# A change to a kernel

A Trainium2 kernel in raw Bass. Each change is traced through the code before it is run; then its result is given, and at the end why.

## The inputs

The reference program's inputs, by name, type and shape:

~~~text
x: float32 [8, 512, 512]
ctx_2048: float32 [8, 512, 1024]
mask_BxS2_fk1: float32 [8, 512]
L0_attn_pos: float32 [1023, 1, 512]
L0_attn_in_proj_weight: float32 [1536, 512]
L0_attn_in_proj_bias: float32 [1536]
L0_attn_pos_proj_weight: float32 [512, 512]
L0_attn_pos_proj_bias: float32 [512]
L0_attn_out_proj_weight: float32 [512, 512]
L0_attn_out_proj_bias: float32 [512]
L0_attn_r_w_bias: float32 [16, 32]
L0_attn_r_r_bias: float32 [16, 32]
L0_xattn_W_src: float32 [1024, 1024]
L0_xattn_b_src: float32 [1024]
L0_xattn_W_tgt: float32 [512, 512]
L0_xattn_b_tgt: float32 [512]
L0_xattn_W_out: float32 [512, 1024]
L0_xattn_b_out: float32 [512]
L0_ffn_w1: float32 [2048, 512]
L0_ffn_b1: float32 [2048]
L0_ffn_w2: float32 [512, 2048]
L0_ffn_b2: float32 [512]
~~~

## The kernel

This version passes the check below. Parts that the changes do not touch are left out, as marked.

~~~python
from contextlib import ExitStack
import concourse.bass as bass
from concourse import mybir
F32 = mybir.dt.float32
F16 = mybir.dt.float16
F8 = mybir.dt.float8e4
ALU = mybir.AluOpType
ACT = mybir.ActivationFunctionType
AX = mybir.AxisListType
P = 128
E = 512
KT = E // P
T = 8
B = 512
NB = B // P
# ... lines 16 to 19 left out
NBATCH = 8
H2, D2 = 8, 64
DV = D2 + 1
FF = 2048
FT = FF // P
WS = 64.0
# ... lines 26 to 31 left out
class Sems:
    def __init__(self, nc, ctx):
        self.nc, self.ctx = nc, ctx
    def __call__(self, name):
        return self.ctx.enter_context(self.nc.semaphore(name))
# ... lines 37 to 42 stand in the diff
    pool.tensor_tensor(vs[:, :], mv[:, 1:2], w.consts[:, 1:2], ALU.add).then_inc(done, 1)
    pool.wait_ge(done, at + 1)
    pool.tensor_tensor(out[:, 0:1], vs[:, :], w.consts[:, 0:1], ALU.pow).then_inc(done, 1)
# ... lines 46 to 49 left out
def identity(nc, pool, ident, made):
    pool.memset(ident[:, :], 0.0).then_inc(made, 1)
    pool.wait_ge(made, 1)
    pool.affine_select(out=ident[:, :], in_=ident[:, :], compare_op=ALU.not_equal, fill=1.0, base=0,
                       pattern=[[-1, P]], channel_multiplier=1).then_inc(made, 1)
def scale_rows(act, raw, step):
    act.activation(raw, raw, ACT.Copy, scale=WS).then_inc(step, 1)
def negated_high_rows(dve, rows, raw, step):
    dve.tensor_scalar(rows, raw, -1.0, None, ALU.mult).then_inc(step, 1)
def split_rows(dve, rows, raw, ident, step):
    dve.scalar_tensor_tensor(out=rows, in0=rows, scalar=ident[0:2, 1:2], in1=raw, op0=ALU.mult,
                             op1=ALU.add).then_inc(step, 1)
def prepare_a(nc, ctx, d, w):
    sb = lambda name, shape, dt: ctx.enter_context(nc.sbuf_tensor(name, shape, dt))
    sem = Sems(nc, ctx)
# ... lines 65 to 75 left out
    trb = [ctx.enter_context(nc.psum_tensor(f"pa_tr{i}", [P, 512], F32)) for i in range(4)]
# ... lines 77 to 79 left out
    made, zeroed, scaled = sem("a_made"), sem("a_zeroed"), sem("a_scaled")
    loaded = {n: sem(f"a_ld_{n}") for n in ("win0", "win1", "win2", "wo", "wp", "ws", "small")}
    tr_filled, tr_hi, tr_lo = sem("a_tr_filled"), sem("a_tr_hi"), sem("a_tr_lo")
    pos_filled, pos_ready, pb_ready = sem("a_pos_filled"), sem("a_pos_ready"), sem("a_pb_ready")
    g_filled, g_hi, g_lo, step = sem("a_g_filled"), sem("a_g_hi"), sem("a_g_lo"), sem("a_step")
# ... lines 85 to 92 left out
    with nc.Block() as block:
        @block.sync
        def _(sp):
# ... lines 96 to 102 left out
            for t in range(2):
                sp.dma_start(w.xn[t][:, :], d.x[t, 0:P, :]).then_inc(w.xn_ld[t], 16)
        @block.scalar
        def _(act):
# ... lines 107 to 117 left out
            for n, (name, _, hi, lo) in enumerate(jobs):
                if n == POS_AT:
                    act.wait_ge(pos_filled, 1)
                    act.activation(posT[:, :, :], posb[:, 0:KT * R].rearrange("p (k r) -> p k r", k=KT),
                                   ACT.Copy).then_inc(pos_ready, 1)
                if n == POS_AT + 2:
                    act.wait_ge(step, 3)
                    scale_rows(act, raw[:, 0:BG], scaled)
                if n == G_AT:
                    for i in range(2):
                        act.wait_ge(g_filled, i + 1)
                        act.activation(w.gT[0][:, 2 * i:2 * i + 2, :, :],
                                       gb[i][:, :].rearrange("p (k h r) -> p k h r", k=2, h=H1), ACT.Copy,
                                       scale=WS).then_inc(g_hi, 1)
                act.wait_ge(tr_filled, n + 1)
                src = trb[n % 4][:, :].rearrange("p (k o) -> p k o", k=4)
                act.activation(hi, src, ACT.Copy, scale=1.0 if lo is None else WS).then_inc(tr_hi, 1)
        @block.gpsimd
        def _(pool):
            identity(nc, pool, w.ident, made)
            pool.memset(w.ones[:, :], 1.0).then_inc(made, 1)
# ... lines 139 to 143 left out
        def _(pe):
# ... lines 145 to 168 left out
            pe.wait_ge(made, 2)
            seen = set()
            for n, (name, src, _, lo) in enumerate(jobs):
# ... lines 172 to 180 left out
                for k in range(4):
                    mm = pe.transpose(trb[n % 4][:, k * P:(k + 1) * P], src[:, k * P:(k + 1) * P], w.ident[:, :])
                mm.then_inc(tr_filled, 1)
        @block.vector
        def _(dve):
            def biases_and_projected_positions():
                dve.wait_ge(loaded["small"], 16 * 12)
                dve.wait_ge(zeroed, 2)
                for q in range(2):
                    dve.tensor_tensor(bqr2[:, :, q], bcols[:, 1, :], bcols[:, 2, :], ALU.add).then_inc(step, 1)
                dve.tensor_tensor(raw[:, 0:E], raw[:, 0:E], rww[:, :], ALU.add).then_inc(step, 1)
# ... lines 192 to 197 left out
                dve.wait_ge(step, 3)
                dve.sem_inc(pb_ready, 1)
            def position_weights():
                dve.wait_ge(g_filled, 3)
                dve.tensor_scalar(raw[:, BG:NROW], g0b[0:2, 0:256], WS, None, ALU.mult).then_inc(step, 1)
                for n in range(2):
                    dve.wait_ge(g_hi, n + 1)
                    dve.scalar_tensor_tensor(
                        out=w.gT[1][:, 2 * n:2 * n + 2, :, :].rearrange("p k h r -> p (k h r)"), in0=gb[n][:, :],
                        scalar=WS, in1=w.gT[0][:, 2 * n:2 * n + 2, :, :].rearrange("p k h r -> p (k h r)"),
                        op0=ALU.mult, op1=ALU.subtract).then_inc(g_lo, 1)
                dve.wait_ge(step, 6)
                negated_high_rows(dve, w.rows[:, BG:NROW], raw[:, BG:NROW], step)
                dve.wait_ge(step, 7)
                split_rows(dve, w.rows[:, BG:NROW], raw[:, BG:NROW], w.ident, step)
            for n, (name, _, hi, lo) in enumerate(jobs):
                if n == POS_AT:
                    biases_and_projected_positions()
                if n == POS_AT + 4:
                    dve.wait_ge(scaled, 1)
                    negated_high_rows(dve, w.rows[:, 0:BG], raw[:, 0:BG], step)
                if n == POS_AT + 8:
                    dve.wait_ge(step, 4)
                    split_rows(dve, w.rows[:, 0:BG], raw[:, 0:BG], w.ident, step)
# ... lines 222 to 224 left out
                src = trb[n % 4][:, :].rearrange("p (k o) -> p k o", k=4)
                if lo is None:
                    dve.sem_inc(tr_lo, 1)
                else:
                    dve.scalar_tensor_tensor(out=lo, in0=src, scalar=WS, in1=hi, op0=ALU.mult,
                                             op1=ALU.subtract).then_inc(tr_lo, 1)
def phase_a(nc, ctx, d, w):
    sb = lambda name, shape, dt: ctx.enter_context(nc.sbuf_tensor(name, shape, dt))
    sem = Sems(nc, ctx)
    pair = lambda name, shape: [sb(f"{name}_{x}", shape, F16) for x in ("hi", "lo")]
    q, k = w.q, w.k
    v = sb("v", [P, T, E], F32)
    bd = sb("bd", [P, T, H1, T], F32)
    pr = sb("pr", [P, T, H1, T], F32)
    prod = sb("prod", [P, T, E], F32)
    mx = sb("mx", [P, T, H1], F32)
    xT = pair("xT", [P, T, KT, P])
# ... lines 242 to 254 left out
    bank = lambda name: ctx.enter_context(nc.psum_tensor(name, [P, 512], F32))
    st_b, xt_b, ct_b = bank("st_b"), bank("xt_b"), bank("ct_b")
    pj_b = [bank(f"pj_b{i}") for i in range(2)]
    sm_b = [bank(f"sm_b{i}") for i in range(2)]
    om_b = bank("om_b")
    names = ("st_filled", "st_hi", "st_lo", "xt_filled", "xt_hi", "xt_lo", "ct_filled", "ct_hi", "ct_lo",
             "pj_filled", "pj_copied", "sm_filled", "sm_hi", "sm_lo", "om_filled", "om_used", "sc_prod", "sc_done",
             "av_prod", "av_done", "probs", "exped", "ln_stats", "ln_mv", "ln_rstd", "ln_done",
             "mk_scaled")
# ... lines 264 to 271 stand in the diff
    m_in = d.mask.rearrange("b (hs st p) -> b hs p st", hs=2, p=P)
    x_in = d.x.rearrange("t (nb p) e -> nb t p e", p=P)
    x1_o = w.x1_d.rearrange("t (nb p) e -> nb t p e", p=P)
    QUARTERS = 8 * NBATCH
    def slots(b, phase):
        for t in range(T):
            off = t + (8 if phase == "AV" else 0)
            yield t, 16 * b + off, off
    def has_transposes(b, off):
        return not (isinstance(b, int) and 16 * b + off + 4 >= QUARTERS)
    def bank4(bank):
        return bank[:, :].rearrange("p (j c) -> p j c", j=4)
    def cT_part(z, off):
        return cT[(off // 4) % 2][z][:, 4 * (off % 2):4 * (off % 2) + 4, (off % 4) // 2 * P:((off % 4) // 2 + 1) * P]
    with nc.Block() as block:
        @block.sync
        def _(sp):
            def load_context(b, off):
                wait_from(sp, s["st_filled"], 16 * b + off - 1)
                stand_alone(sp, alone["sp"])
                sp.dma_start(cn[off % 2][:, :], ctx_q[2 * b + off // 8, (off % 8) // 4, (off % 4) // 2, :,
                                                      off % 2, :]).then_inc(cn_ld[off % 2], 16)
            def load_mask(b, off):
# ... lines 295 to 298 left out
                with nc.allow_non_contiguous_dma(reason="a mask as a column"):
                    sp.dma_start(mk[(off // 4) % 2][:, :], m_in[2 * b + off // 8, (off % 8) // 4]).then_inc(
                        mk_ld[(off // 4) % 2], 16)
            def load_x(b, t):
                wait_from(sp, s["xt_filled"], 8 * b + t - 1)
                stand_alone(sp, alone["sp"])
                sp.dma_start(xn[t % 2][:, :], x_in[b, t]).then_inc(xn_ld[t % 2], 16)
            def store_stage(b, off):
# ... lines 307 to 310 left out
                for z in range(2):
                    if c < 2:
                        dst = kt_out[batch, z, :, 2 * c:2 * c + 2, hs * 256:(hs + 1) * 256]
                        src = stage[off % 2][z][:, :].rearrange("p (o s) -> p o s", o=2)
                    else:
                        dst = v_out[batch, z, 2 * hs + c - 2]
                        src = stage[off % 2][z][:, :]
                    sp.dma_start(dst, src).then_inc(st_out[off % 2], 16)
            def load_residual(b, t):
                sp.wait_ge(s["om_used"], 8 * b + max(t, 1))
                stand_alone(sp, alone["sp"])
                sp.dma_start(xres[t % 2][:, :], x_in[b, t]).then_inc(xres_ld[t % 2], 16)
            def store_x1(b, t):
                sp.wait_ge(s["ln_done"], 8 * b + t + 1)
                stand_alone(sp, alone["sp"])
                sp.dma_start(x1_o[b, t], x1[t % 2][:, :]).then_inc(x1_out[t % 2], 16)
            def s_phase(b, tail):
                for t, _, off in slots(b, "S"):
# ... lines 329 to 335 left out
                    if t < T - 1:
                        store_stage(b, off)
            def load_x_next(b, t):
                if not (isinstance(b, int) and b == NB - 1):
                    load_x(b + 1, t)
            def av_phase(b):
                load_x_next(b, 0)
                store_stage(b, T - 1)
                for t, _, off in slots(b, "AV"):
                    if has_transposes(b, off + 1):
                        load_context(b, off + 5)
                    if t < T - 1:
# ... lines 348 to 355 left out
            for i in range(2):
                sp.sem_inc(x1_out[i], 16)
# ... lines 358 to 360 left out
            for t in range(2, T):
# ... lines 362 to 365 left out
            with sp.Fori(0, NB - 1) as b:
                av_phase(b)
                s_phase(b + 1, True)
            if w.b_ld is not None:
                sp.wait_ge(s["sc_done"], 8 * NB)
                sp.dma_start(w.wt_n, d.tgt_w.rearrange("(o p) k -> p o k", p=P)).then_inc(w.b_ld["wt"], 16)
                sp.dma_start(w.wx_n, d.xout_w.rearrange("(o p) k -> p o k", p=P)).then_inc(w.b_ld["wx"], 16)
            av_phase(NB - 1)
# ... lines 374 to 382 stand in the diff
                i = (off // 4) % 2
                wait_from(pool, s["sm_lo"], 16 * b + off - 4)
                pool.wait_ge(mk_ld[i], 16 * (2 * b + off // 8 + 1))
# ... lines 386 to 404 left out
            with pool.Fori(0, NB - 1) as b:
                av_phase(b)
                s_phase(b + 1, True)
            av_phase(NB - 1)
            for t in (6, 7):
                norm_factors(NB - 1, t)
        @block.tensor
        def _(pe):
            def context_transposes(b, off):
                wait_from(pe, s["st_lo"], 16 * b + off)
                pe.wait_ge(cn_ld[off % 2], 16 * (8 * b + off // 2 + 1))
# ... lines 416 to 418 left out
            def x_transposes(b, t):
                wait_from(pe, s["xt_lo"], 8 * b + t)
                pe.wait_ge(xn_ld[t % 2], 16 * (4 * b + t // 2 + 1))
                for j in range(KT):
                    mm = pe.transpose(xt_b[:, j * P:(j + 1) * P], xn[t % 2][:, j * P:(j + 1) * P], w.ident[:, :])
# ... lines 424 to 440 left out
            def queries_keys(b, t):
# ... lines 442 to 445 left out
                rel = slice(T - 1 - t, 2 * T - 1 - t)
# ... lines 447 to 523 left out
        def _(act):
            def context_hi(b, off):
                act.wait_ge(s["st_filled"], 16 * b + off + 1)
                act.activation(cT_part(0, off), bank4(st_b), ACT.Copy).then_inc(s["st_hi"], 1)
            def x_hi(b, t):
                act.wait_ge(s["xt_filled"], 8 * b + t + 1)
                act.activation(xT[0][:, t, :, :], bank4(xt_b), ACT.Copy).then_inc(s["xt_hi"], 1)
            def context1_hi(b, t):
                act.wait_ge(s["ct_filled"], 8 * b + t + 1)
                act.activation(c1T[0][:, :, :], bank4(ct_b), ACT.Copy).then_inc(s["ct_hi"], 1)
            def copy_projection(b, c, t, dst, free):
                wait_from(act, *free)
                act.wait_ge(s["pj_filled"], 32 * b + c + 1)
                src = pj_b[c % 2]
                src = src[:, 0:P].rearrange("p (h r) -> p h r", h=H1) if dst is bd else src[:, :]
                act.activation(dst[:, t], src, ACT.Copy, scale=1.0 / WS).then_inc(s["pj_copied"], 1)
# ... lines 540 to 547 left out
            def stage_hi(b, off):
                n = 16 * b + off
                act.wait_ge(s["sm_filled"], n + 1)
                wait_from(act, st_out[off % 2], 32 * (8 * b + off // 2))
# ... lines 552 to 609 left out
        def _(dve):
            def low(dst, bank, hi, done, count, out):
                dve.wait_ge(done, count)
                dve.tensor_tensor(dst, bank, hi, ALU.subtract).then_inc(out, 1)
# ... lines 614 to 619 left out
            def stage_lo(b, off):
                scale = mks[(off // 4) % 2][:, off % 4 - 2:off % 4 - 1] if off % 4 >= 2 else 1.0 / WS
                hi, lo = stage[off % 2]
# ... lines 623 to 672 left out
            def residual_and_moments(b, t):
                n, i = 8 * b + t, t % 2
                dve.wait_ge(s["om_filled"], n + 1)
                dve.wait_ge(xres_ld[i], 16 * (4 * b + t // 2 + 1))
                dve.wait_ge(x1_out[i], 16 * (4 * b + t // 2 + 1))
# ... lines 678 to 695 left out
            def av_phase(b):
                last = isinstance(b, int) and b == NB - 1
# ... lines 698 to 717 left out
            for t in range(T):
# ... lines 719 to 722 left out
            with dve.Fori(0, NB - 1) as b:
                av_phase(b)
                s_phase(b + 1, True)
            av_phase(NB - 1)
            context1_lo(NB - 1, 7)
            for t in (6, 7):
                residual_and_moments(NB - 1, t)
def phase_b(nc, ctx, d, w):
    sb = lambda name, shape, dt: ctx.enter_context(nc.sbuf_tensor(name, shape, dt))
    sem = Sems(nc, ctx)
    pair = lambda name, shape: [sb(f"{name}_{x}", shape, F16) for x in ("hi", "lo")]
    wtT, wxT, w1T = pair("wtT", [P, KT, E]), pair("wxT", [P, 2 * KT, E]), pair("w1T", [P, KT, FF])
    w2T = sb("w2T", [P, FT, E], F8)
    rows_b = sb("rows_b", [2, E], F16)
    b2q = sb("b2q", [1, E], F16)
    b1, bt = sb("b1", [P, FT], F32), sb("bt", [P, 4], F32)
# ... lines 739 to 744 left out
    q1 = sb("q1", [P, H2, B], F16)
    q2 = sb("q2", [P, H2, B], F16)
    k2 = sb("k2", [P, H2, B], F16)
    k1 = sb("k1", [P, H2, B], F16)
    v_hi, v_lo = sb("v_hi", [P, 4, H2, DV], F16), sb("v_lo", [P, 4, E], F16)
    mz = sb("mz", [P, 8, DV], F16)
# ... lines 751 to 760 left out
    hq = sb("hq", [P, FT, B], F8)
    w1_n = [z[:, 2 * i:2 * i + 2, :].rearrange("p a b -> p (a b)").bitcast(F32) for z in x2T for i in range(2)]
    w2_n = [hq[:, 4 * i:4 * i + 4, :].rearrange("p a b -> p (a b)").bitcast(F32) for i in range(4)]
# ... lines 764 to 769 left out
    bank = lambda name: ctx.enter_context(nc.psum_tensor(name, [P, 512], F32))
    st_b = [bank(f"b_st{i}") for i in range(2)]
    sx_b = [bank(f"b_sx{i}") for i in range(2)]
    ff_b = [bank(f"b_ff{i}") for i in range(2)]
    av_b, mr_b = bank("b_av"), bank("b_mr")
    tq_b, om_b = [*st_b, mr_b, av_b], [*sx_b, *ff_b]
    names = ("xt_filled", "xt_hi", "xt_lo", "q_filled", "q_masked", "q_hi", "q_lo", "m_made", "sx_filled", "sx_max",
             "negm", "mr_filled", "mr_copied", "st_filled", "st_exp", "p_hi", "p_lo", "av_filled", "o_rden",
# ... lines 778 to 784 stand in the diff
    xr_ld = [sem(f"B_xr_ld{i}") for i in range(4)]
    out_st = [sem(f"B_out_st{i}") for i in range(4)]
    w1_ld, w2_ld = ([sem(f"B_{n}_ld{i}") for i in range(4)] for n in ("w1", "w2"))
    alone = {e: sem(f"B_alone_{e}") for e in ("sp", "dve", "pe", "act")}
    x1_in = w.x1_d.rearrange("b (tt p) e -> b p tt e", p=P)
    k_in = w.kT_d.rearrange("b z (h d) s -> b z d h s", h=H2)
# ... lines 791 to 793 left out
    col = lambda z, i: z[:, :, i * P:(i + 1) * P]
    bank4 = lambda z: z[:, :].rearrange("p (j c) -> p j c", j=4)
    jobs = [(w.wt_n[:, o_, :], col(wtT[0], o_), col(wtT[1], o_)) for o_ in range(4)]
# ... lines 797 to 803 stand in the diff
            def load_heads(b, first):
                if not first:
# ... lines 806 to 808 left out
                with nc.allow_non_contiguous_dma(reason="a mask as a column"):
                    sp.dma_start(mcol[:, :], m_col[b]).then_inc(s["m_ld"], 16)
                sp.dma_start(k1[0:D2, :, :], k_in[b, 0]).then_inc(s["k_ld"], 16)
                sp.dma_start(k1[D2:2 * D2, :, :], k_in[b, 1]).then_inc(s["k_ld"], 16)
                sp.dma_start(k2[0:D2, :, :], k_in[b, 0]).then_inc(s["k_ld"], 16)
                if not first:
                    sp.wait_ge(s["av_filled"], 8 * b)
                    stand_alone(sp, alone["sp"])
                for st in range(4):
                    sp.dma_start(v_hi[:, st, :, 0:D2], v_in[b, 0][:, st, :].rearrange("p (h d) -> p h d", h=H2)
                                 ).then_inc(s["v_ld"], 16)
                sp.dma_start(v_lo[:, :, :], v_in[b, 1]).then_inc(s["v_ld"], 16)
            def load_x1(b, first):
                if not first:
# ... lines 823 to 825 left out
            def load_residual(b, tt, first):
                if not first:
# ... lines 828 to 830 left out
            def queries(b, g):
                sp.wait_ge(s["q_lo"], 4 * b + 2 * g + 2)
                stand_alone(sp, alone["sp"])
                for a in range(2):
                    rows, tiles = slice(a * D2, (a + 1) * D2), slice(2 * g, 2 * g + 2)
                    heads = slice(4 * g + a, 4 * g + 4, 2)
                    for dst in (q1[0:D2, heads, :], q1[D2:2 * D2, heads, :]):
                        sp.dma_start(dst, qn[0][rows, tiles, :]).then_inc(qs_ld[g], 16)
                    sp.dma_start(q2[0:D2, heads, :], qn[1][rows, tiles, :]).then_inc(qs_ld[g], 16)
# ... lines 840 to 843 left out
            def load_weights(n):
                if n >= 4:
                    sp.wait_ge(s["w1_filled"], n - 3)
                sp.dma_start(w1_n[n % 4], d.w1[n * P:(n + 1) * P, :]).then_inc(w1_ld[n % 4], 16)
                if n >= 4:
# ... lines 849 to 856 stand in the diff
            for n in range(4):
                load_weights(n)
            load_x1(1, False)
            sp.wait_ge(s["wq_filled"], 4)
            for tt in range(4):
                load_residual(0, tt, True)
            for n in range(4, FT):
                load_weights(n)
            load_heads(1, False)
            with sp.Fori(0, NBATCH - 2) as b:
                for g in range(2):
                    queries(b + 1, g)
# ... lines 869 to 874 left out
            last = NBATCH - 1
            for g in range(2):
                queries(last, g)
# ... lines 878 to 882 left out
                store(last, tt)
            for tt in range(4):
# ... lines 885 to 897 stand in the diff
                    for tt in range(4):
                        pool.wait_ge(s[l + "_mv"], 4 * b + tt + 1)
# ... lines 900 to 902 left out
        def _(pe):
            def transposes(bank, src, done):
                for j in range(4):
                    mm = pe.transpose(bank[:, j * P:(j + 1) * P], src[:, j * P:(j + 1) * P], w.ident[:, :])
                mm.then_inc(done, 1)
            def products(out, operands, bias, done, start=True):
                for n, (a, c) in enumerate(operands):
                    end = bias is None and done is not None and n == len(operands) - 1
                    mm = pe.matmul(out, a, c, start=(start and n == 0), stop=end)
                if bias is not None:
                    mm = pe.matmul(out, bias[0], bias[1], start=False, stop=True)
                if done is not None:
                    mm.then_inc(done, 1)
            def x1_transposes(b, first):
                pe.wait_ge(s["x_ld"], 16 * (b + 1))
                for tt in range(4):
                    if not first:
                        pe.wait_ge(s["ot_lo"], 4 * (b - 1) + tt + 1)
                    transposes(tq_b[tt], x1n[:, tt, :], s["xt_filled"])
            def queries(b, i):
                if i == 0:
                    pe.wait_ge(s["xt_lo"], 4 * b + 4)
                products(tq_b[i][:, :], [t for j in range(KT) for t in terms([col(z, i)[:, j] for z in wtT],
                                                                             [z[:, j, :] for z in x1T])],
                         None, s["q_filled"])
            def scores(b, h, half):
                for tt in (2 * half, 2 * half + 1):
                    if h or tt >= 2:
                        pe.wait_ge(s["sx_max"], 32 * b + 4 * h + tt - 1)
                    pe.matmul(sx_b[tt % 2][:, :], q1[:, h, tt * P:(tt + 1) * P], k1[:, h, :], start=True,
                              stop=True).then_inc(s["sx_filled"], 1)
            def maximum_row(b, h):
                pe.wait_ge(s["negm"], 8 * b + h + 1)
                for tt in range(4):
                    mm = pe.matmul(mr_b[0:DV, tt * P:(tt + 1) * P], mz[:, 4 * (h % 2) + tt, :], ident16[:, :],
                                   start=True, stop=True)
                mm.then_inc(s["mr_filled"], 1)
            def transposed_scores(b, h, half):
                for st in (2 * half, 2 * half + 1):
# ... lines 942 to 947 left out
                    pe.matmul(st_b[st % 2][:, :], k2[:, h, keys], q2[:, h, :], start=False,
                              stop=True).then_inc(s["st_filled"], 1)
            def values(b, h):
# ... lines 951 to 953 left out
                hi, lo = ph
                for tt in range(4):
                    dst = av_b[:, tt * DV:(tt + 1) * DV]
                    rows = slice(tt * P, (tt + 1) * P)
                    for st in range(4):
                        pe.matmul(dst, hi[:, st, rows], v_hi[:, st, h, :], start=(st == 0), stop=False)
                        pe.matmul(dst[:, 0:D2], hi[:, st, rows], v_lo[:, st, h * D2:(h + 1) * D2], start=False,
                                  stop=False)
# ... lines 962 to 971 stand in the diff
                    return weight_transposes(f)
                if f == 0:
                    pe.wait_ge(s["x2t_lo"], 4 * b + 4)
                if f >= 2:
                    pe.wait_ge(s["relu"], 16 * b + f - 1)
                products(ff_b[f % 2][:, :], [t for j in range(KT) for t in terms([col(z, f)[:, j] for z in w1T],
                                                                                 [z[:, j, :] for z in x2T])],
                         None, s["f1_filled"])
            def feed_forward2(b, tt):
                if b is None:
                    return
                if tt == 0:
                    pe.wait_ge(s["relu"], 16 * b + 16)
# ... lines 985 to 987 left out
                    stand_alone(pe, alone["pe"])
                products(ff_b[tt % 2][:, :], [(col(hq, tt)[:, f], w2T[:, f, :]) for f in range(FT)],
# ... lines 990 to 1000 stand in the diff
                    if h + 1 == H2 // 2:
                        pe.wait_ge(qs_ld[1], 96 * (b + 1))
                    if h + 1 < H2:
                        scores(b, h + 1, 0)
                    transposed_scores(b, h, 0)
                    if h == 1:
                        pe.wait_ge(s["v_ld"], 80 * (b + 1))
                    if h:
# ... lines 1009 to 1021 stand in the diff
                feed_forward2(ff, 2)
                feed_forward2(ff, 3)
                pe.wait_ge(s["o_norm"], 8 * b + 8)
                for tt in range(4):
                    transposes(tq_b[tt], o[:, tt, :], s["ot_filled"])
                for tt in range(4):
                    if tt >= 2:
# ... lines 1029 to 1035 stand in the diff
            def output_rest(b):
                pe.wait_ge(s["ot_lo"], 4 * b + 4)
                for tt in range(4):
# ... lines 1039 to 1044 stand in the diff
                    transposes(om_b[tt], x2[:, tt, :], s["x2t_filled"])
            for n, (src, _, _) in enumerate(jobs):
                if n in (0, 4):
                    pe.wait_ge(w.b_ld["wx" if n else "wt"], 16)
                if n >= 4:
                    pe.wait_ge(s["wq_lo"], n - 3)
# ... lines 1051 to 1068 stand in the diff
            x2_transposes(last)
            for f in range(FT):
                feed_forward1(last, f)
# ... lines 1072 to 1074 left out
        def _(act):
            def hi(dst, src, filled, count, done, scale=1.0):
                act.wait_ge(filled, count)
                act.activation(dst, src, ACT.Copy, scale=scale).then_inc(done, 1)
            def maximum_row(b, h):
                act.wait_ge(s["mr_filled"], 8 * b + h + 1)
                act.activation(q2[D2:DV, h, :], mr_b[D2:DV, :], ACT.Copy).then_inc(s["mr_copied"], 1)
            def normalize(l, b, tt):
                act.wait_ge(s[l + "_rstd"], 4 * (4 * b + tt) + 4)
                f = rstd[tt + (4 if l == "l3" else 0)]
# ... lines 1085 to 1093 stand in the diff
                act.wait_ge(s["f1_filled"], 16 * b + f + 1)
                stand_alone(act, alone["act"])
                act.activation(hq[:, f, :], ff_b[f % 2][:, :], ACT.Relu, bias=b1[:, f:f + 1], scale=1.0 / WS,
                               saturate=False).then_inc(s["relu"], 1)
            def exponentials(b, h, half):
                for st in (2 * half, 2 * half + 1):
# ... lines 1100 to 1102 left out
                    act.activation(pf[:, st, :], st_b[st % 2][:, :], ACT.Exp, bias=mbias[:, st:st + 1],
                                   scale=D2 ** -0.5).then_inc(s["st_exp"], 1)
            def exponentials_high(b, h, half):
# ... lines 1106 to 1108 left out
                hi(ph[0][:, part, :], pf[:, part, :], s["st_exp"], 32 * b + 4 * h + 2 * half + 2, s["p_hi"])
            def x1_hi(b):
                for tt in range(4):
                    hi(col(x1T[0], tt), bank4(tq_b[tt]), s["xt_filled"], 4 * b + tt + 1, s["xt_hi"])
            def queries_hi(b, i):
# ... lines 1114 to 1132 stand in the diff
                for tt in range(4):
                    hi(col(oT[0], tt), bank4(tq_b[tt]), s["ot_filled"], 4 * b + tt + 1, s["ot_hi"])
                if ff is not None:
                    normalize("l3", ff, 2)
                    normalize("l3", ff, 3)
            def x2_hi(b):
                for tt in range(4):
                    hi(col(x2T[0], tt), bank4(om_b[tt]), s["x2t_filled"], 4 * b + tt + 1, s["x2t_hi"])
            for z in range(2):
                act.dma_start(raw[z:z + 1, :], d.xout_b.rearrange("(a n) -> a n", a=1)).then_inc(s["rows_ld"], 16)
            act.dma_start(b2_n[:, :], d.b2.rearrange("(a n) -> a n", a=1)).then_inc(s["rows_ld"], 16)
            with nc.allow_non_contiguous_dma(reason="a bias as a column"):
                act.dma_start(b1[:, :], d.b1.rearrange("(o p) -> p o", p=P)).then_inc(s["cols_ld"], 16)
                act.dma_start(bt[:, :], d.tgt_b.rearrange("(o p) -> p o", p=P)).then_inc(s["cols_ld"], 16)
            for n, (_, high, _) in enumerate(jobs):
                hi(high, bank4(om_b[n % 4]), s["wq_filled"], n + 1, s["wq_hi"], WS)
            x1_hi(0)
# ... lines 1150 to 1156 stand in the diff
                for tt in range(3):
                    normalize("l2", b, tt)
# ... lines 1159 to 1166 stand in the diff
            for tt in range(4):
                normalize("l2", last, tt)
            x2_hi(last)
            for f in range(FT):
                relu(last, f)
# ... lines 1172 to 1174 left out
        def _(dve):
            def low(dst, bank, hi, done, count, out):
                dve.wait_ge(done, count)
                dve.tensor_tensor(dst, bank, hi, ALU.subtract).then_inc(out, 1)
            def weights_low(dst, bank, hi, done, count, out):
                dve.wait_ge(done, count)
                dve.scalar_tensor_tensor(out=dst, in0=bank4(bank), scalar=WS, in1=hi, op0=ALU.mult,
# ... lines 1182 to 1188 stand in the diff
                stand_alone(dve, alone["dve"])
                dve.bn_aggr(mv[i][:, :], stats[i % 4][:, :]).then_inc(s[l + "_mv"], 1)
            def masks(b):
# ... lines 1192 to 1196 left out
                dve.tensor_scalar(mrow[:, :], mrow[:, :], 1.0 / WS, None, ALU.mult).then_inc(s["m_made"], 1)
            def queries_masked(b, i):
                if i == 0:
                    dve.wait_ge(s["m_made"], 3 * b + 3)
                dve.wait_ge(s["q_filled"], 4 * b + i + 1)
                if i >= 2:
                    dve.wait_ge(s["q_lo"], 4 * b + i - 1)
                dve.scalar_tensor_tensor(out=qf[i % 2][:, :], in0=tq_b[i][:, :], scalar=bt[:, i:i + 1],
                                         in1=mrow[:, :], op0=ALU.add, op1=ALU.mult).then_inc(s["q_masked"], 1)
            def queries_low(b, i):
                low(qn[1][:, i, :], qf[i % 2][:, :], qn[0][:, i, :], s["q_hi"], 4 * b + i + 1, s["q_lo"])
            def maximum(b, h, half):
                for tt in (2 * half, 2 * half + 1):
                    dve.wait_ge(s["sx_filled"], 32 * b + 4 * h + tt + 1)
                    if h or tt:
                        dve.wait_ge(s["sx_max"], 32 * b + 4 * h + tt)
                    stand_alone(dve, alone["dve"])
                    dve.tensor_tensor_reduce(junk[:, :], sx_b[tt % 2][:, :], mneg[:, :], 1.0, NEG, ALU.add, ALU.max,
                                             mx[:, h % 2, tt:tt + 1]).then_inc(s["sx_max"], 1)
                if half:
                    dve.wait_ge(s["sx_max"], 32 * b + 4 * h + 4)
                    dve.tensor_scalar(mz[:, 4 * (h % 2):4 * (h % 2) + 4, D2], mx[:, h % 2, :], -1.0, None,
                                      ALU.mult).then_inc(s["negm"], 1)
# ... lines 1220 to 1223 left out
            def normalized(b, h):
                av = av_b[:, 0:4 * DV].rearrange("p (t c) -> p t c", t=4)
                dve.wait_ge(s["av_filled"], 8 * b + h + 1)
                dve.reciprocal(rden[:, h % 2, :], av[:, :, D2]).then_inc(s["o_rden"], 1)
                dve.wait_ge(s["o_rden"], 8 * b + h + 1)
                dve.tensor_tensor(o[:, :, h * D2:(h + 1) * D2], av[:, :, 0:D2],
                                  rden[:, h % 2, :].unsqueeze(2).to_broadcast([P, 4, D2]),
                                  ALU.mult).then_inc(s["o_norm"], 1)
            def feed_forward_sum(b, tt):
                if b is None:
# ... lines 1234 to 1238 left out
                dve.tensor_copy(f16o[i][:, :], ff_b[i][:, :]).then_inc(s["f2_used"], 1)
                dve.wait_ge(s["f2_used"], n + 1)
                dve.tensor_tensor(x2[:, tt, :], f16o[i][:, :], x2[:, tt, :], ALU.add).then_inc(s["f2_sum"], 1)
                dve.wait_ge(s["f2_sum"], n + 1)
# ... lines 1243 to 1251 stand in the diff
                    if h:
                        normalized(b, h - 1)
# ... lines 1254 to 1264 stand in the diff
                feed_forward_sum(ff, 2)
# ... lines 1266 to 1271 stand in the diff
            def residual(b, tt):
                n = 4 * b + tt
                dve.wait_ge(s["om_filled"], n + 1)
                dve.wait_ge(xr_ld[tt], 16 * (b + 1))
                dve.scalar_tensor_tensor(out=x2[:, tt, :], in0=om_b[tt][:, :], scalar=1.0 / WS,
                                         in1=x2[:, tt, :], op0=ALU.mult, op1=ALU.add).then_inc(s["om_used"], 1)
                dve.wait_ge(s["om_used"], n + 1)
                moments("l2", x2[:, tt, :], n, tt)
# ... lines 1280 to 1285 stand in the diff
            dve.tensor_scalar(bt[:, :], bt[:, :], WS, None, ALU.mult).then_inc(s["step"], 1)
            dve.wait_ge(s["rows_ld"], 16 * 3)
            dve.tensor_copy(b2q[:, :], b2_n[:, :]).then_inc(s["step"], 1)
            dve.tensor_scalar(raw[:, :], raw[:, :], WS, None, ALU.mult).then_inc(s["step"], 1)
            dve.wait_ge(s["step"], 3)
            negated_high_rows(dve, rows_b[:, :], raw[:, :], s["step"])
            dve.wait_ge(s["step"], 4)
# ... lines 1293 to 1319 stand in the diff
                residual(last, tt)
            x2_low(last)
# ... lines 1322 to 1325 left out
def decoder_layer(nc, d, stop_after=None):
    w = Names()
    w.x1_d = nc.dram_tensor("x1_scratch", [T, B, E], F32).ap() if stop_after is None else d.x1_d
    w.kT_d = nc.dram_tensor("kT_scratch", [NBATCH, 2, E, B], F16).ap() if stop_after is None else d.kT_d
    w.v_d = nc.dram_tensor("v_scratch", [NBATCH, 2, B, E], F16).ap() if stop_after is None else d.v_d
    with ExitStack() as both:
        keep = lambda ctx, name, shape, dt: ctx.enter_context(nc.sbuf_tensor(name, shape, dt))
        pair = lambda ctx, name, shape: [keep(ctx, f"{name}_{x}", shape, F16) for x in ("hi", "lo")]
        w.ident = keep(both, "ident", [P, P], F32)
        w.ones = keep(both, "ones", [P, 256], F16)
        w.consts = keep(both, "consts", [P, 5], F32)
        w.q = keep(both, "q", [P, T, E], F32)
# ... lines 1338 to 1343 stand in the diff
            w.woT = pair(a, "woT", [P, KT, E])
            w.wsT = pair(a, "wsT", [P, CT, 2 * E])
            w.gT = pair(a, "gT", [P, KT, H1, R])
            w.rows = keep(a, "rows", [2, NROW], F16)
            w.xn = [keep(a, f"xn{i}", [P, E], F32) for i in range(2)]
            w.xn_ld = [Sems(nc, a)(f"A_xn_ld{i}") for i in range(2)]
# ... lines 1350 to 1357 left out
_INS = {"x": "x", "ctx": "ctx_2048", "mask": "mask_BxS2_fk1", "pos": "L0_attn_pos", "in_w": "L0_attn_in_proj_weight",
# ... lines 1359 to 1361 left out
        "tgt_b": "L0_xattn_b_tgt", "xout_w": "L0_xattn_W_out", "xout_b": "L0_xattn_b_out", "w1": "L0_ffn_w1",
        "b1": "L0_ffn_b1", "w2": "L0_ffn_w2", "b2": "L0_ffn_b2"}
def kernel(**inputs):
# ... lines 1365 to 1375 left out
    d.out = nc.dram_tensor("out_0_dram", (T, B, E), F32, kind="ExternalOutput").ap()
    decoder_layer(nc, d)
    return _run(nc, [arrays], core_ids=[0]).results[0]["out_0_dram"]
~~~

## The check

Each version is built for the chip and then run in the instruction-level simulator with its race detector on. The run must end, and the outputs must be finite and agree with the reference within bounds. A version can fail by a data race, a semaphore race, a deadlock, NaN or inf, wrong values, a read of memory that it has not written, or a refusal by the build. The simulator fills memory that was never written with NaN and refuses most reads of bytes that still belong to an earlier tile.

## Change 1, to the kernel above

~~~diff
--- before.py
+++ after.py
@@ -37,6 +37,10 @@
 def wait_from(eng, sem, value):
     if not isinstance(value, int) or value > 0:
         eng.wait_ge(sem, value)
+def all_stored(sp, w):
+    for i in range(2):
+        sp.wait_ge(w.st_out[i], 16 * 2 * 8 * NBATCH // 2)
+        sp.wait_ge(w.x1_out[i], 16 * (NB * T // 2 + 1))
 def stand_alone(eng, sem):
     eng.sem_inc(sem, 1)
 def layer_norm_factors(pool, w, mv, vs, out, done, at):
@@ -264,8 +268,8 @@
     s = {n: sem("A_" + n) for n in names}
     alone = {e: sem(f"A_alone_{e}") for e in ("sp", "dve")}
     by2 = lambda n: [sem(f"A_{n}{i}") for i in range(2)]
-    xres_ld, cn_ld, mk_ld, st_out, x1_out = (by2(n) for n in ("xres_ld", "cn_ld", "mk_ld", "st_out", "x1_out"))
-    xn, xn_ld = w.xn, w.xn_ld
+    xres_ld, cn_ld, mk_ld = (by2(n) for n in ("xres_ld", "cn_ld", "mk_ld"))
+    xn, xn_ld, st_out, x1_out = w.xn, w.xn_ld, w.st_out, w.x1_out
     ctx_q = d.ctx.rearrange("b (hs st p) (kh k) -> b hs st p kh k", hs=2, st=2, kh=2)
     kt_out = w.kT_d.rearrange("b z (o p) s -> b z p o s", p=P)
     v_out = w.v_d.rearrange("b z (st p) o -> b z st p o", p=P)
@@ -374,9 +378,8 @@
             load_residual(NB - 1, 7)
             for t in range(5, 8):
                 store_x1(NB - 1, t)
-            for i in range(2):
-                sp.wait_ge(st_out[i], 32 * QUARTERS // 2)
-                sp.wait_ge(x1_out[i], 16 * (NB * T // 2 + 1))
+            if w.b_ld is None:
+                all_stored(sp, w)
         @block.gpsimd
         def _(pool):
             def scale_mask(b, off):
@@ -778,7 +781,7 @@
              "o_norm", "ot_filled", "ot_hi", "ot_lo", "om_filled", "om_used", "x2t_filled", "x2t_hi", "x2t_lo",
              "f1_filled", "relu", "f2_filled", "f2_used", "f2_sum", "l2_stats", "l2_mv", "l2_rstd", "l2_done",
              "l3_stats", "l3_mv", "l3_rstd", "l3_done", "x_ld", "m_ld", "k_ld", "v_ld",
-             "rows_ld", "cols_ld", "made", "step", "wq_filled", "wq_hi", "wq_lo", "w1_filled", "w1_hi", "w1_lo",
+             "rows_ld", "cols_ld", "made", "rows_made", "step", "wq_filled", "wq_hi", "wq_lo", "w1_filled", "w1_hi", "w1_lo",
              "w2_filled", "w2_done")
     s = {n: sem("B_" + n) for n in names}
     qs_ld = [sem(f"B_qs_ld{i}") for i in range(2)]
@@ -797,7 +800,6 @@
     jobs += [(w.wx_n[:, o_, k * 512:(k + 1) * 512], col(wxT[0][:, 4 * k:4 * k + 4, :], o_),
               col(wxT[1][:, 4 * k:4 * k + 4, :], o_)) for o_ in range(4) for k in range(2)]
     w2_dst = lambda n: col(w2T[:, 4 * (n % 4):4 * (n % 4) + 4, :], n // 4)
-    MADE = 6
     with nc.Block() as block:
         @block.sync
         def _(sp):
@@ -849,8 +851,8 @@
                     sp.wait_ge(s["w2_filled"], n - 3)
                 sp.dma_start(w2_n[n % 4], d.w2[n // 4 * P:(n // 4 + 1) * P, n % 4 * 512:(n % 4 + 1) * 512]
                              ).then_inc(w2_ld[n % 4], 16)
+            all_stored(sp, w)
             load_x1(0, True)
-            sp.wait_ge(s["made"], MADE)
             load_heads(0, True)
             for g in range(2):
                 queries(0, g)
@@ -885,13 +887,7 @@
                 sp.wait_ge(out_st[tt], 16 * NBATCH)
         @block.gpsimd
         def _(pool):
-            pool.memset(k2[D2:P, :, :], 0.0).then_inc(s["made"], 1)
-            pool.memset(q2[D2:P, :, :], 0.0).then_inc(s["made"], 1)
-            pool.wait_ge(s["made"], 2)
-            pool.memset(k2[D2:D2 + 1, :, :], 1.0).then_inc(s["made"], 1)
-            pool.wait_ge(s["made"], 3)
             pool.memset(v_hi[:, :, :, D2:DV], 1.0).then_inc(s["made"], 1)
-            pool.memset(mz[:, :, :], 0.0).then_inc(s["made"], 1)
             pool.tensor_copy(ident16[:, :], w.ident[:, :]).then_inc(s["made"], 1)
             with pool.Fori(0, NBATCH) as b:
                 for l in ("l2", "l3"):
@@ -962,10 +958,11 @@
                         mm = pe.matmul(dst, lo[:, st, rows], v_hi[:, st, h, :], start=False, stop=(st == 3))
                 mm.then_inc(s["av_filled"], 1)
             def weight_transposes(n):
-                for src, ld, bank, name in ((w1_n, w1_ld, ff_b[0], "w1"), (w2_n, w2_ld, ff_b[1], "w2")):
+                for src, ld, bank, name, last_reader in ((w1_n, w1_ld, ff_b[n % 2], "w1", "w2_done"),
+                                                         (w2_n, w2_ld, ff_b[1 - n % 2], "w2", "w1_lo")):
                     pe.wait_ge(ld[n % 4], 16 * (n // 4 + 1))
                     if n:
-                        pe.wait_ge(s["w1_lo" if name == "w1" else "w2_done"], n)
+                        pe.wait_ge(s[last_reader], n)
                     transposes(bank, src[n % 4], s[name + "_filled"])
             def feed_forward1(b, f):
                 if b is None:
@@ -990,11 +987,6 @@
                          (w.ones[0:1, 0:P], b2q[:, :]), s["f2_filled"])
             def heads(b, ff):
                 feed_forward1(ff, 0)
-                pe.wait_ge(s["k_ld"], 48 * (b + 1))
-                pe.wait_ge(qs_ld[0], 96 * (b + 1))
-                scores(b, 0, 0)
-                scores(b, 0, 1)
-                feed_forward1(ff, 1)
                 pe.wait_ge(s["q_masked"], 4 * b + 4)
                 maximum_row(b, 0)
                 for h in range(H2):
@@ -1009,13 +1001,11 @@
                         values(b, h - 1)
                     if h + 1 < H2:
                         scores(b, h + 1, 1)
-                    if h:
-                        feed_forward1(ff, 2 * h)
+                    feed_forward1(ff, 2 * h + 1)
                     transposed_scores(b, h, 1)
                     if h + 1 < H2:
                         maximum_row(b, h + 1)
-                    if h:
-                        feed_forward1(ff, 2 * h + 1)
+                        feed_forward1(ff, 2 * h + 2)
                 feed_forward2(ff, 0)
                 feed_forward2(ff, 1)
                 values(b, H2 - 1)
@@ -1029,7 +1019,7 @@
                         if ff is not None:
                             pe.wait_ge(s["f2_used"], 4 * ff + tt + 1)
                         else:
-                            pe.wait_ge(s["w1_lo" if tt == 2 else "w2_done"], FT)
+                            pe.wait_ge(s["w2_done" if tt == 2 else "w1_lo"], FT)
                     products(om_b[tt][:, :], [t for j in range(KT) for t in terms([col(z, tt)[:, j] for z in x1T],
                                                                                   [z[:, j, :] for z in wxT])],
                              None, None)
@@ -1039,6 +1029,17 @@
                     products(om_b[tt][:, :], [t for j in range(KT) for t in terms(
                         [col(z, tt)[:, j] for z in oT], [z[:, KT + j, :] for z in wxT])],
                              (w.ones[0:2, 0:P], rows_b[:, :]), s["om_filled"], start=False)
+            def queries_and_first_scores(b, ff):
+                for i in range(3):
+                    queries(b, i)
+                if ff is not None:
+                    x2_transposes(ff)
+                    pe.wait_ge(s["x2t_lo"], 4 * ff + 2)
+                pe.wait_ge(s["k_ld"], 48 * (b + 1))
+                pe.wait_ge(qs_ld[0], 96 * (b + 1))
+                scores(b, 0, 0)
+                queries(b, 3)
+                scores(b, 0, 1)
             def x2_transposes(b):
                 for tt in range(4):
                     pe.wait_ge(s["l2_done"], 4 * b + tt + 1)
@@ -1051,18 +1052,14 @@
                 transposes(om_b[n % 4], src, s["wq_filled"])
             x1_transposes(0, True)
             pe.wait_ge(s["wq_lo"], len(jobs))
-            for i in range(4):
-                queries(0, i)
-            pe.wait_ge(s["made"], MADE)
+            queries_and_first_scores(0, None)
+            pe.wait_ge(s["rows_made"], 4)
+            pe.wait_ge(s["made"], 2)
             heads(0, None)
             with pe.Fori(0, NBATCH - 1) as b:
                 x1_transposes(b + 1, False)
                 output_rest(b)
-                queries(b + 1, 0)
-                queries(b + 1, 1)
-                x2_transposes(b)
-                queries(b + 1, 2)
-                queries(b + 1, 3)
+                queries_and_first_scores(b + 1, b)
                 heads(b + 1, b)
             last = NBATCH - 1
             output_rest(last)
@@ -1085,9 +1082,9 @@
                 act.activation(x2[:, tt, :], x2[:, tt, :], ACT.Identity, bias=f[:, 1:2],
                                scale=f[:, 0:1]).then_inc(s[l + "_done"], 1)
             def weights_high(n):
-                hi(col(w1T[0], n), bank4(ff_b[0]), s["w1_filled"], n + 1, s["w1_hi"], WS)
+                hi(col(w1T[0], n), bank4(ff_b[n % 2]), s["w1_filled"], n + 1, s["w1_hi"], WS)
                 act.wait_ge(s["w2_filled"], n + 1)
-                act.activation(w2_dst(n), bank4(ff_b[1]), ACT.Copy, saturate=False).then_inc(s["w2_done"], 1)
+                act.activation(w2_dst(n), bank4(ff_b[1 - n % 2]), ACT.Copy, saturate=False).then_inc(s["w2_done"], 1)
             def relu(b, f):
                 if b is None:
                     return weights_high(f)
@@ -1114,19 +1111,17 @@
                 hi(qn[0][:, i, :], qf[i % 2][:, :], s["q_masked"], 4 * b + i + 1, s["q_hi"])
             def heads(b, ff):
                 relu(ff, 0)
-                relu(ff, 1)
                 maximum_row(b, 0)
                 for h in range(H2):
                     exponentials(b, h, 0)
                     exponentials_high(b, h, 0)
-                    if h:
-                        relu(ff, 2 * h)
+                    relu(ff, 2 * h + 1)
                     exponentials(b, h, 1)
                     if h + 1 < H2:
                         maximum_row(b, h + 1)
                     exponentials_high(b, h, 1)
-                    if h:
-                        relu(ff, 2 * h + 1)
+                    if h + 1 < H2:
+                        relu(ff, 2 * h + 2)
                 if ff is not None:
                     normalize("l3", ff, 0)
                     normalize("l3", ff, 1)
@@ -1150,7 +1145,7 @@
             for i in range(4):
                 queries_hi(0, i)
             act.wait_ge(s["cols_ld"], 32)
-            act.wait_ge(s["made"], MADE)
+            act.wait_ge(s["rows_made"], 4)
             heads(0, None)
             with act.Fori(0, NBATCH - 1) as b:
                 x1_hi(b + 1)
@@ -1159,8 +1154,8 @@
                 queries_hi(b + 1, 0)
                 normalize("l2", b, 3)
                 queries_hi(b + 1, 1)
+                queries_hi(b + 1, 2)
                 x2_hi(b)
-                queries_hi(b + 1, 2)
                 queries_hi(b + 1, 3)
                 heads(b + 1, b)
             last = NBATCH - 1
@@ -1182,7 +1177,7 @@
                                          op1=ALU.subtract).then_inc(out, 1)
             def w1_low(ff, n):
                 if ff is None:
-                    weights_low(col(w1T[1], n), ff_b[0], col(w1T[0], n), s["w1_hi"], n + 1, s["w1_lo"])
+                    weights_low(col(w1T[1], n), ff_b[n % 2], col(w1T[0], n), s["w1_hi"], n + 1, s["w1_lo"])
             def moments(l, x, n, i):
                 dve.bn_stats(stats[i % 4][:, :], x).then_inc(s[l + "_stats"], 1)
                 dve.wait_ge(s[l + "_stats"], n + 1)
@@ -1243,9 +1238,6 @@
                 moments("l3", x2[:, tt, :], n, 4 + tt)
             def heads(b, ff):
                 w1_low(ff, 0)
-                maximum(b, 0, 0)
-                maximum(b, 0, 1)
-                w1_low(ff, 1)
                 for h in range(H2):
                     if h + 1 < H2:
                         maximum(b, h + 1, 0)
@@ -1254,11 +1246,10 @@
                     if h + 1 < H2:
                         maximum(b, h + 1, 1)
                     exponentials_low(b, h, 0)
-                    if h:
-                        w1_low(ff, 2 * h)
+                    w1_low(ff, 2 * h + 1)
                     exponentials_low(b, h, 1)
-                    if h:
-                        w1_low(ff, 2 * h + 1)
+                    if h + 1 < H2:
+                        w1_low(ff, 2 * h + 2)
                 feed_forward_sum(ff, 0)
                 feed_forward_sum(ff, 1)
                 normalized(b, H2 - 1)
@@ -1266,6 +1257,19 @@
                 feed_forward_sum(ff, 3)
                 for tt in range(4):
                     low(col(oT[1], tt), bank4(tq_b[tt]), col(oT[0], tt), s["ot_hi"], 4 * b + tt + 1, s["ot_lo"])
+            def queries_and_first_maximum(b, ff):
+                queries_masked(b, 0)
+                queries_masked(b, 1)
+                queries_low(b, 0)
+                queries_low(b, 1)
+                queries_masked(b, 2)
+                if ff is not None:
+                    x2_low(ff)
+                maximum(b, 0, 0)
+                queries_low(b, 2)
+                queries_masked(b, 3)
+                queries_low(b, 3)
+                maximum(b, 0, 1)
             def x1_low(b):
                 for tt in range(4):
                     low(col(x1T[1], tt), bank4(tq_b[tt]), col(x1T[0], tt), s["xt_hi"], 4 * b + tt + 1, s["xt_lo"])
@@ -1280,6 +1284,10 @@
             def x2_low(b):
                 for tt in range(4):
                     low(col(x2T[1], tt), bank4(om_b[tt]), col(x2T[0], tt), s["x2t_hi"], 4 * b + tt + 1, s["x2t_lo"])
+            for z in (k2[D2:P, :, :], q2[D2:P, :, :], mz[:, :, :]):
+                dve.memset(z, 0.0).then_inc(s["rows_made"], 1)
+            dve.wait_ge(s["rows_made"], 3)
+            dve.memset(k2[D2:D2 + 1, :, :], 1.0).then_inc(s["rows_made"], 1)
             for n, (_, high, lo) in enumerate(jobs):
                 weights_low(lo, om_b[n % 4], high, s["wq_hi"], n + 1, s["wq_lo"])
             dve.wait_ge(s["cols_ld"], 32)
@@ -1293,27 +1301,14 @@
             split_rows(dve, rows_b[:, :], raw[:, :], w.ident, s["step"])
             masks(0)
             x1_low(0)
-            dve.wait_ge(s["made"], MADE)
-            for g in (0, 2):
-                for i in (g, g + 1):
-                    queries_masked(0, i)
-                for i in (g, g + 1):
-                    queries_low(0, i)
+            queries_and_first_maximum(0, None)
             heads(0, None)
             with dve.Fori(0, NBATCH - 1) as b:
                 masks(b + 1)
                 x1_low(b + 1)
                 for tt in range(4):
                     residual(b, tt)
-                for i in (0, 1):
-                    queries_masked(b + 1, i)
-                for i in (0, 1):
-                    queries_low(b + 1, i)
-                x2_low(b)
-                for i in (2, 3):
-                    queries_masked(b + 1, i)
-                for i in (2, 3):
-                    queries_low(b + 1, i)
+                queries_and_first_maximum(b + 1, b)
                 heads(b + 1, b)
             last = NBATCH - 1
             for tt in range(4):
@@ -1338,6 +1333,7 @@
         w.k = keep(both, "k", [P, T, E], F32)
         w.wt_n, w.wx_n = w.q[:, 4:8, :], w.k[:, :, :].rearrange("p (o z) e -> p o (z e)", z=2)
         sem = Sems(nc, both)
+        w.st_out, w.x1_out = ([sem(f"A_{n}{i}") for i in range(2)] for n in ("st_out", "x1_out"))
         w.b_ld = {n: sem("B_ld_" + n) for n in ("wt", "wx")} if stop_after is None else None
         with ExitStack() as a:
             w.winT = pair(a, "winT", [P, KT, 3 * E])
~~~

### Trace

1. The diff in order.
 - New `all_stored`: waits on `w.st_out` and `w.x1_out`. Those four semaphores move to context `both`.
 - Phase A's SP tail keeps the waits only if `w.b_ld is None`.
 - `rows_made` is new and `MADE = 6` goes. SP in phase B calls `all_stored` before `load_x1(0, True)` and loses its `made` wait.
 - Pool keeps two `made` increments (`v_hi` column, `ident16`). The clears of `k2`, `q2`, `mz` go to DVE.
 - `weight_transposes`, `weights_high` and `w1_low` swap `ff_b[n % 2]` and `ff_b[1 - n % 2]`. The `tt >= 2` waits before `om_b[tt]` swap too.
 - PE, ACT and DVE `heads` run slices 2h+1 and 2h+2. The scores and maxima of head 0 move ahead of `heads`, among queries 2 and 3 and the x2 transposes (`sx_b`, `tq_b`, `om_b`). ACT puts `queries_hi(b + 1, 2)` before `x2_hi(b)`.

2. Store counts. `16 * 2 * 8 * NBATCH // 2` = 1024, and the old `32 * QUARTERS // 2` with QUARTERS = 64 is 1024. For x1: 16 * (4 * 8 // 2 + 1) = 272, with 16 coming from the initial `sem_inc` and 16 stores of 16 per buffer. Both are final totals, so no partial mix of DMA increments meets them. The semaphores live in `both` and are not released between the phases. The DRAM reads of `x1_d`, `kT_d` and `v_d` by SP all follow `all_stored`. Closed for DRAM.

3. SBUF behind the stores. DVE waits `x1_out[i]` only to 16*(4b+t//2+1), so the x1 stores of t = 6, 7 in the last batch may still read `x1` when phase B starts, and late `stage` stores may too. Can a phase B write hit those bytes? SP's own loads follow `all_stored`, and writes that depend on x1 or the mask follow those loads. Early writers that do not: ACT and DVE into `wtT`, `wxT`; DVE into `k2`, `q2`, `mz`, `rows_b`, `b2q`, `bt`, `raw`; Pool into `v_hi`, `ident16`; ACT DMAs into `raw`, `b2_n`, `b1`, `bt`.
 The printed sizes give, from the start of context `a`: `winT` 24576, `woT` 8192, `wsT` 32768 (taking CT = 8 from `cT_part`), `gT` 4096, `xn` 4096, then `v` to `xT` 57856: 131584 bytes plus `rows`. `stage` and `x1` are not among the tensors printed up to `xT`, so if they are allocated in order after it they lie higher. In phase B `wtT` to `bt` take 67664, the four q/k tensors 32768, and `v_hi`, `v_lo`, `mz` 9296: 109728 plus lines 739-744. The large early targets end about 22 KB below, less those lines. The places of `raw`, `b2_n`, `ident16`, `stage` and `x1` are left out. No printed line shows an overlap, and none orders these writers after the stores, so a risk stays open.

4. Initial fills. DVE clears three, waits `rows_made` 3, then writes 1.0 to `k2[64:65]`: the overlapping write is ordered. PE and ACT wait 4, the total. ACT's `q2[D2:DV]` copy, PE's reads of `k2` and `mz`, and DVE's own `mz[..., D2]` write all come later. `made` reaches 2 in all and PE waits for 2, which covers `v_hi` and `ident16`. SP's unguarded loads use `k2[0:64]` and `v_hi[..., 0:64]`, and its loads of `q2[0:64]` wait for `q_lo`; the fills use partitions 64-127 or column 64. The bytes are disjoint.

5. Weight banks. n=0: w1 in bank 0, w2 in bank 1. n=1: w1 in bank 1, last read by w2 n=0, with `w2_done >= 1`; w2 in bank 0, last read by w1 n=0, with `w1_lo >= 1`, and the low read itself waits for `w1_hi`. n=7 repeats n=1 with 7. n=15: w1 in `ff_b[1]`, w2 in `ff_b[0]`. Then om_b[2] = `ff_b[0]` waits `w2_done` 16 and om_b[3] = `ff_b[1]` waits `w1_lo` 16. The readers match. ACT and DVE index the same banks.

6. Slice counts. f = 0, then h=0: 1, 2; h=3: 7, 8; h=7: 15 only, since `2 * h + 2` sits under `h + 1 < H2` on all three engines. So 0 to 15 once each, and PE's `relu >= 16b + f - 1` guards the bank of f-2.

7. Does the denser weave deadlock? In batch 0 at h=3, PE slice 7 needs `w2_done` 7 and `w1_lo` 7: ACT slice 6 and DVE slice 6 close their h=2 trips, after exponentials whose scores PE has already issued. PE slice 8 needs ACT slice 7, placed after `exponentials_high(b, 3, 0)`, and DVE slice 7, placed after maxima of head 4 whose scores were issued. ACT's `exponentials(b, 3, 1)` follows its slice 7, and PE issues slice 7 before `transposed_scores(b, 3, 1)`. No cycle; h=0 has the same order.

8. Queries and first scores, b+1 = 1, ff = 0. DVE `queries_masked(1, 2)` waits `q_lo` 5, `queries_masked(1, 3)` waits 6; both lows are issued already. SP group 0 waits `q_lo` 6, then raises `qs_ld[0]` to 192, which PE awaits for `scores(1, 0, 0)`. That needs no query 3. DVE then takes `maximum(1, 0, 0)`, and query 3 follows on PE. SP group 1 waits 8, reached by `queries_low(1, 3)`. In batch 0 SP loads weights only after `q_lo` 4, which DVE reaches before `heads`. No circle.

9. Is `sx_b` still holding x2 transposes when scores write it? `om_b[0:2]` are `sx_b`. PE waits `x2t_lo >= 4 * ff + 2`, and each low waits for its ACT high, so both readers of both banks are finished. In batch 0 `wq_lo` at `len(jobs)` frees them. The second half waits `sx_max` 32b+1 and 32b+2, the first-half maxima. `ff_b` is guarded by `x2t_lo >= 4b + 4` in slice 0. The Trainium skill's PSUM page asks for this guard by bank and quadrant.

10. ACT order 0, 1, 2, x2, 3: `queries_hi` 2 needs masked 2, which DVE issues before `x2_low`; `x2_hi` needs transposes after PE query 2; `queries_hi` 3 needs masked 3, after `maximum(b, 0, 0)`. All meet. `mr_b`, `st_b` and `av_b` are reused only after `q_masked >= 4b + 4`. SP's rewrite of `q1`, `q2` for a new batch follows that batch's `q_filled`, which the Trainium skill's in-order matmul completion places after the old reads.

11. Weighing: counts, banks and weave close. The riskiest new access is the set of early phase B writes beside the last store reads of `x1` and `stage`. For the large targets the printed sizes keep them apart; for the small ones the placement is left out. The forecast is a pass, with a data race as the alternative.

Verdict before the run: it passes the check (chance of passing: 70 in 100).

### Result

The version failed with a data race.

~~~text
RaceCondition: Single-core race (core 0)
WRITE(v_hi) without proper synchronization with prior op WRITE(v_hi) which is Pool instruction #161, but this WRITE is only synchronized with Pool instructions through #160. The current op is SDMA packets on HWDGE queue of SP (qSPDynamicHW) engines 0,1,2,3,4,5,6,7,8,9,10,11,12,13,14,15 (#318 on engine 0).
The two writes touch different bytes of one aligned 4-byte SBUF block, which the hardware read-modify-writes as a unit.
Prior Instruction I-6178 :  PL Memset out=[dt.float16@v_hi_set+64:[[2080, 128], [65, 32]]] mode=Const constant=15360  update:S[B_made]++1
Current Instruction I-5869 :  SP DMACopy out=[dt.float16@v_hi_set:[[2080, 128], [65, 8], [1, 64]]] in=[dt.float16@v_scratch_set:[[64, 1024], [1, 1], [1, 64]]] queue=qSPDynamicHW mode=Copy oob_is_err=True cce_op=AluOpType.bypass single_packet=False ant_dge_precooked=False  update:S[B_v_ld]+=16
~~~

## Trying a fix

The message reports two writes to `v_hi`: Pool's memset of column 64 (instruction #161) and SP's load of columns 0 to 63, ordered behind Pool only through #160. A head's row has 65 float16 elements, 130 bytes. Head 0's column 64 fills bytes 128 and 129; head 1's column 0 fills 130 and 131, in the same aligned 4-byte block. Step 4 calls the bytes disjoint, which is true but not enough: the block is read, modified and written as a unit. The change deleted `sp.wait_ge(s["made"], MADE)` before `load_heads(0, True)`; `all_stored` orders only stores. SP must wait for the memset. A wait for 2, Pool's whole count, covers it without a partial count. The `k2` and `q2` fills lie on other partitions than SP's loads and need nothing.

~~~diff
--- before.py
+++ after.py
@@ -854,4 +854,5 @@
             all_stored(sp, w)
             load_x1(0, True)
+            sp.wait_ge(s["made"], 2)
             load_heads(0, True)
             for g in range(2):
~~~

SP reaches the first `v_hi` load only after both Pool increments, so the shared blocks are written in order; later loads follow in SP's program. Pool's two instructions wait for nothing SP issues after this point, so no circle arises, and 2 is the final count of `made`. The remaining risk is a second race that this one hid: the early phase B writes beside the last `x1` and `stage` stores, or the new weave of later batches. A pass is likelier. Chance of passing: 77 in 100.

The patched version passed the check.

The run confirms the cure in the simulator; the patched version was not run on a chip. The patch adds more order than needed: SP now waits before `load_heads(0, True)`, so the mask, `k1` and `k2` loads, which do not use Pool's `ident16` copy, also follow it, as does everything SP issues later. That overlap is given up; the rest of the change stays. The run does not settle the placements that step 3 left open.

## Why change 1 failed

The deciding rule comes from the message: an engine's write and a DMA's write to different bytes in one aligned 4-byte SBUF block must be ordered. Before the change, SP's wait for `MADE` ordered them. Later batches wait on `av_filled`, behind PE's wait for `made`.

By the message's account of the hardware, a chip is exposed too. The Trainium skill's DMA page says SDMA does read-modify-write below 512 B, and these runs are 128 B; the 4-byte granule is the message's alone.

The trace in hindsight. Step 4 went wrong: "The bytes are disjoint." It took disjoint elements as enough for two unordered writers. For `k2` and `q2` that stands. For `v_hi` both writers touch the same partitions, and `DV = D2 + 1` gives an odd row of 2-byte elements. Step 1 saw the SP wait go, and step 4 noted the loads as "unguarded", so only the word arithmetic was missing. Step 11 inherited the error: it named the early phase B writes as the riskiest new access, while the race lay in the loads that step 4 had passed.

Step 3 raised another possible race, early phase B writes against late reads of `x1` and `stage`. The patched version leaves that arrangement as it was, apart from SP's own later start, and the check reported nothing there.

To carry over: when a change leaves an engine's SBUF write and a DMA's SBUF write unordered, such as a fill and a load into the same tensor, compare the two writes by aligned 4-byte block per partition, not by element; a 2-byte dtype with an odd row such as 65 makes neighbours share a block.
